# A change to a kernel

A Trainium2 kernel in raw Bass. Each change is traced through the code before it is run; then its result is given, and at the end why.

## The inputs

The reference program's inputs, by name, type and shape:

~~~text
x: float32 [625, 512]
src: int32 [10000]
dst: int32 [10000]
edge_attr_64: float32 [10000, 64]
edge_weight: float32 [10000]
node_vec1: float32 [625, 1]
L0_gnn_W_e: float32 [8, 512, 64]
L0_gnn_W_r: float32 [8, 512, 64]
L0_gnn_a: float32 [8, 320]
L0_ffn_w_gate: float32 [1408, 512]
L0_ffn_w_up: float32 [1408, 512]
L0_ffn_w_down: float32 [512, 1408]
L1_gnn_Wm: float32 [512, 256]
L1_gnn_bm: float32 [256]
L1_gnn_W1: float32 [512, 128]
L1_gnn_b1: float32 [128]
L1_gnn_gamma: float32 [128]
L1_gnn_beta: float32 [128]
L1_gnn_W2: float32 [128, 512]
L1_gnn_b2: float32 [512]
L1_ffn_gate_w: float32 [512, 8]
L1_ffn_W1: float32 [8, 512, 64]
L1_ffn_W2: float32 [8, 64, 512]
L1_ffn_W3: float32 [8, 512, 64]
L2_gnn_Ws: float32 [3, 576, 512]
L2_gnn_bs: float32 [3, 512]
L2_gnn_gammas: float32 [3, 512]
L2_gnn_betas: float32 [3, 512]
L2_ffn_Wg: float32 [512, 8]
L2_ffn_W1: float32 [8, 512, 64]
L2_ffn_b1: float32 [8, 64]
L2_ffn_W2: float32 [8, 64, 512]
L2_ffn_b2: float32 [8, 512]
L3_gnn_f_w1: float32 [64, 16]
L3_gnn_f_b1: float32 [16]
L3_gnn_f_w2: float32 [16, 16]
L3_gnn_f_b2: float32 [16]
L3_gnn_s1_w: float32 [4, 16, 512]
L3_gnn_s1_b: float32 [4, 512]
L3_gnn_b1_w: float32 [4, 16, 512]
L3_gnn_b1_b: float32 [4, 512]
L3_gnn_wq: float32 [4, 512, 512]
L3_gnn_bq: float32 [4, 512]
L3_gnn_wk: float32 [4, 512, 512]
L3_gnn_bk: float32 [4, 512]
L3_gnn_wv: float32 [4, 512, 512]
L3_gnn_bv: float32 [4, 512]
L3_gnn_wo: float32 [4, 512, 512]
L3_gnn_bo: float32 [4, 512]
L3_gnn_s2_w: float32 [4, 16, 512]
L3_gnn_s2_b: float32 [4, 512]
L3_gnn_b2_w: float32 [4, 16, 512]
L3_gnn_b2_b: float32 [4, 512]
L3_gnn_m_w1: float32 [4, 512, 512]
L3_gnn_m_b1: float32 [4, 512]
L3_gnn_m_w2: float32 [4, 512, 512]
L3_gnn_m_b2: float32 [4, 512]
L3_ffn_gate_w: float32 [8, 512]
L3_ffn_biases: float32 [8]
L3_ffn_w1: float32 [8, 512, 1024]
L3_ffn_w3: float32 [8, 512, 1024]
L3_ffn_w2: float32 [8, 1024, 512]
L3_ffn_sw1: float32 [512, 1024]
L3_ffn_sw3: float32 [512, 1024]
L3_ffn_sw2: float32 [1024, 512]
~~~

## The kernel

This version passes the check below. Parts that the changes do not touch are left out, as marked.

~~~python
from contextlib import ExitStack, contextmanager
import numpy as np
import concourse.bass as bass
from concourse import mybir
F32, F32R, BF16, I16, I32, U32 = (mybir.dt.float32, mybir.dt.float32r, mybir.dt.bfloat16,
                                  mybir.dt.int16, mybir.dt.int32, mybir.dt.uint32)
ALU, ACT, AX = mybir.AluOpType, mybir.ActivationFunctionType, mybir.AxisListType
N, E, D = 625, 10000, 512
P, NT = 125, 5
ET = E // P
GROUPS = ET // 4
CHUNKS = GROUPS // 2
PAIR_ROWS = 128 * 3053
K4 = D // 128
HEADS0, DH0 = 8, 64
# ... lines 16 to 19 left out
BANK = 512
# ... lines 21 to 23 left out
MARKS = ET // STEPS
# ... lines 25 to 44 left out
    def add(self, sem, n=1):
        self.count[sem.name] = self.count.get(sem.name, 0) + n
        return self.now(sem)
    def now(self, sem):
        c = self.count.get(sem.name, 0)
        if self.turn is None:
            return c
        return self.turn * self.per.get(sem.name, 0) + c
# ... lines 53 to 55 left out
        self.turn, self.per, before = turn, per, dict(self.count)
# ... lines 57 to 63 left out
SLOT_LOADS = (0, 2, 6, 11, SLOTS_X)
# ... lines 65 to 81 left out
def groups_of(u):
    return ([(j, c, WIDTHS[u]) for j in range(2) for c in range(K4)]
            + [(2, c, D) for c in range(WIDTHS[u] // 128)])
# ... lines 85 to 115 left out
def bcast(row, at, n, parts):
    return row[bass.ds(at, n)].partition_broadcast(parts)
class Slot:
    def __init__(self, ap, filled, taken):
        self.ap, self.filled, self.taken = ap, filled, taken
class Slots:
    def __init__(self, slots, tally):
        self.slots, self.tally, self.turn = slots, tally, {"T": 0, "W": 0, "N": 0}
    def next(self, kind):
        s = self.slots[kind][self.turn[kind] % 2]
        self.turn[kind] += 1
        first = self.tally.turn is None and self.tally.count.get(s.filled.name, 0) == 0
        before = None if first else self.tally.now(s.filled)
        return s, self.tally.add(s.filled), before
    def skip(self, **kinds):
        for kind, n in kinds.items():
            for _ in range(n):
                self.next(kind)
    def align(self):
        self.turn = {"T": 0, "W": 0, "N": 0}
def program(nc, a, out, loops):
    ctx = ExitStack()
    def sb(name, shape, dt=F32):
        return ctx.enter_context(nc.sbuf_tensor(name, shape, dt))
    def passing(name, shape, dt=F32):
        with nc.sbuf_tensor(name, shape, dt) as t:
            return t
    def sem(name):
        return ctx.enter_context(nc.semaphore(name))
# ... lines 145 to 148 left out
    y_slots = nc.dram_tensor("y_slots", [ROWS_A_SLOT * SLOTS_X, D], F32, kind="Internal").ap()
# ... lines 150 to 156 stand in the diff
        CNT = CNT_ROWS[0:P, :, :]
        MASK_FLAT = sb("MASK", [P, NT * N + 1], BF16)
        MASK = MASK_FLAT[:, 0:NT * N].rearrange("p (a b) -> p a b", a=NT)
        CWP = MASK_FLAT[:, 0:4 * ET].rearrange("p (e c) -> p e c", c=4)
        G_ROWS = sb("G", [128, NT, N])
        G = G_ROWS[0:P, :, :]
# ... lines 163 to 168 stand in the diff
        PC = sb("PC", [128, 3 * K4 * BLOCKS])
# ... lines 170 to 172 left out
        ONES = sb("ONES", [128, 128])
# ... lines 174 to 188 left out
        SIDX = sb("SIDX", [128, ET], U32)
        FS_ROWS = sb("FS", [128, 9 * ET])
        FS = FS_ROWS[0:P, :].rearrange("p (r e) -> p r e", r=9)
# ... lines 192 to 204 stand in the diff
        WG = sb("WG", [128, 3, K4, 8])
        BI = sb("BI", [P, 8])
# ... lines 207 to 218 stand in the diff
            MODR = passing("MODR", [128, 2, D], F32R)
        ctx.enter_context(nc.sbuf_tensor("AR_rest", [128, PR_ + R_END], F32))
        def view(at, parts, *shape, dt=F32):
            n = 1
            for s in shape:
                n *= s
            words = n if dt in (F32, I32, U32) else (n + 1) // 2
            v = AR[0:parts, at:at + words]
            if dt != F32:
                v = v.bitcast(dt)[:, 0:n]
            if len(shape) == 1:
                return v
            names = "abc"[:len(shape)]
            return v.rearrange(f"p ({' '.join(names)}) -> p {' '.join(names)}",
                               **{k: s for k, s in zip(names[1:], shape[1:])})
# ... lines 234 to 236 left out
        PT = view(PT_, P, NT, N)
        KT = view(KT_, 128, HEADS3, N)
        V = view(V_, P, NT, D)
# ... lines 240 to 245 stand in the diff
        THIRD = WR[:, 0, 2, :]
        SRC_ROWS, DST_ROWS = (THIRD[0:ET, P * i:P * (i + 1)].bitcast(I32) for i in range(2))
        WEIGHT_ROWS, KEYT, EXP_ROWS = (THIRD[0:ET, P * i:P * (i + 1)] for i in range(2, 5))
        V3 = THIRD[:, 640:1024].rearrange("p (c n) -> p c n", c=K4)
        FROM = [THIRD[0:P, 1024 + 250 * b:1274 + 250 * b].bitcast(BF16) for b in range(4)]
        Z = [WR[0:P, 0, 1, D * b:D * (b + 1)] for b in range(4)]
# ... lines 252 to 257 left out
        FIRST = WR[:, 0, 0, :]
        ERR = [FIRST[0:P, 256 * b:256 * (b + 1)].rearrange("p (a b) -> p a b", a=4) for b in range(2)]
        S1 = [FIRST[0:P, 512 + 256 * b:512 + 256 * (b + 1)].bitcast(BF16).rearrange(
            "p (a b) -> p a b", a=4) for b in range(PARTS)]
# ... lines 262 to 268 stand in the diff
        XGT = [MODW[:, b, :].rearrange("p (c n) -> p c n", c=K4) for b in range(2)]
        HTX = [MODW[:, 2 + b, :].rearrange("p (c n) -> p c n", c=K4) for b in range(2)]
# ... lines 271 to 279 left out
        SEAT = FS_ROWS[0:P, 456:456 + 2 * NT]
# ... lines 281 to 290 stand in the diff
        ROW = [view(PT_ + 1250 + 512 * b, P, D) for b in range(2)]
        MF = view(KT_, P, NT, 256)
        HB = view(V_, P, NT, 128)
        HBT = view(V_ + 640, 128, N)
# ... lines 295 to 297 left out
        EMR = view(PT_ + 1250, 64, N)
        ZC = view(PT_ + 1875, 16, N)
# ... lines 300 to 308 stand in the diff
            return WR[:, s, j, :].rearrange("p (c n) -> p c n", c=K4)[:, :, 0:n]
        PS = ctx.enter_context(nc.psum_tensor("PS", [128, 8 * BANK], F32))
        slots = {}
        for kind, at, size in (("T", 0, BANK), ("W", 2 * BANK, 2 * BANK), ("N", 6 * BANK, BANK)):
# ... lines 313 to 319 stand in the diff
        loaded = [sem("weights_in_0"), sem("weights_in_1")]
# ... lines 321 to 327 left out
        uv_ready, hr_split = sem("uv_ready"), sem("hr_split")
        ids_in = [sem(f"edge_ids_in_{b}") for b in range(2)]
        apart_ready, from_ready, hot_built = sem("apart_ready"), sem("from_ready"), sem("hot_built")
        diff_filled, diff_taken, score_ready = sem("diff_filled"), sem("diff_taken"), sem("score_ready")
        weighed_ready = sem("weighed_ready")
# ... lines 333 to 338 left out
        graph_filled, graph_taken = sem("graph_filled"), sem("graph_taken")
# ... lines 340 to 346 stand in the diff
        bent_ready, slope_ready, bend_ready = sem("bent_ready"), sem("slope_ready"), sem("bend_ready")
# ... lines 348 to 350 left out
        weights_summed, prob_ready = sem("weights_summed"), sem("prob_ready")
        relu_ready = sem("relu_ready")
        last_prob_ready, bias_added = sem("last_prob_ready"), sem("bias_added")
        absw_ready, kept_ready, quant_ready = sem("absw_ready"), sem("kept_ready"), sem("quant_ready")
# ... lines 355 to 381 left out
        def loads(sp):
# ... lines 383 to 388 left out
            def load(mats):
                k = batch[0]
                batch[0] += 1
                if k >= 2:
                    sp.wait_ge(weights_used, k - 1)
                for dst, src in mats:
                    sp.dma_start(dst, src).then_inc(loaded[k % 2], 16)
                    landed[k % 2] += 16
            def mat(s, j, name, at=None):
                src = a[name] if at is None else a[name][at]
                return WR[:, s, j, :], src
# ... lines 400 to 410 left out
            for b in range(2):
                sp.dma_start(pair_sums[b].rearrange("(p q) c -> p (q c)", p=128)
                             .rearrange("p (a q) -> p a q", a=2),
                             FLAT[1].unsqueeze(1).broadcast_to([128, 2, 3053])).then_inc(sums_cleared, 16)
            edge_ids(0)
            edge_ids(1)
            sp.dma_start(pair_scores.rearrange("(p q) h -> p (q h)", p=128)
                         .rearrange("p (a q) -> p a q", a=8),
                         FLAT[0].unsqueeze(1).broadcast_to([128, 8, 3053])).then_inc(scores_cleared, 16)
            load([mat(1, 0, "gate", 0), mat(1, 1, "up", 0), mat(1, 2, "down", 0)])
            sp.wait_ge(hr_split, NT)
# ... lines 422 to 424 left out
            for g in range(4, GROUPS + 1):
# ... lines 426 to 428 left out
                j = (g - 1) // 2
# ... lines 430 to 459 stand in the diff
                  (WR[:, 0, 2, 0:D], a["W2"])])
            load([mat(1, j, x) for j, x in enumerate(("e_W1", "e_W3", "e_W2"))])
# ... lines 462 to 471 left out
            def mlp_rows(i):
# ... lines 473 to 475 left out
                sp.dma_start(BR[0:P, 2, :], bcast(a["brow"], i * 3 * D + 2 * D, D, P)).then_inc(br2_in, 16)
            sp.dma_start(EMN, bcast(a["noise"], 0, N, 64)).then_inc(noise_in, 16)
# ... lines 478 to 520 left out
            def slot_rows(b):
                lo, hi = SLOT_LOADS[b], SLOT_LOADS[b + 1]
# ... lines 523 to 538 left out
        def _(sp):
# ... lines 540 to 545 left out
        def _(pe):
            n = Tally("pe")
            psum = Slots(slots, n)
            mm = nc.tensor.matmul
            def fill(kind):
                s, _, before = psum.next(kind)
                if before is not None:
                    pe.wait_ge(s.taken, before)
                return s
# ... lines 555 to 568 left out
            def tile(t):
                return slice(P * t, P * (t + 1))
            def turn_y(ready):
                for t in range(NT):
                    s = fill("T")
                    if ready is not None:
                        pe.wait_ge(ready, n.add(ready))
                    for c in range(K4):
                        last = nc.tensor.transpose(s.ap[:, P * c:P * (c + 1)],
                                                   Y[0:P, t, 128 * c:128 * (c + 1)], ID[0:P, 0:P])
                    last.then_inc(s.filled, 1)
                all_taken("T")
            def transpose_y():
                turn_y(y_ready)
            def all_taken(kinds):
                for kind in kinds:
                    for s in slots[kind]:
                        pe.wait_ge(s.taken, n.now(s.filled))
# ... lines 587 to 641 left out
            pe.wait_ge(uv_ready, 1)
# ... lines 643 to 648 left out
            s = fill("W")
# ... lines 650 to 662 stand in the diff
                    mm(PS[0:128, at:at + size], ZB[:, 0:128], ZB[:, 0:size], start=True,
# ... lines 664 to 669 left out
            def difference(m):
                g, j = divmod(m, 4)
                if j == 0:
                    pe.wait_ge(hot_built, NT * (g + 1))
# ... lines 674 to 682 stand in the diff
# ... lines 683 to 692 left out
            pe.wait_ge(hr_split, NT)
            for m in range(ET + 4):
# ... lines 695 to 698 left out
                if m >= 4:
# ... lines 700 to 723 stand in the diff
            def turn_head(k):
                pe.wait_ge(weights_summed, k + 1)
                if k:
                    pe.wait_ge(heads_taken, k)
                for c in range(NT):
                    last = nc.tensor.transpose(TURNED[:, c, 0:P], SP0[k % 4][:, tile(c)], ID[0:P, 0:P])
# ... lines 730 to 735 stand in the diff
            for k in range(HEADS_ALL):
# ... lines 737 to 742 stand in the diff
                    o = fill("N")
# ... lines 744 to 753 left out
            pe.wait_ge(raw_taken, HEADS_ALL)
            pe.wait_ge(heads_taken, HEADS_ALL)
# ... lines 756 to 950 left out
            def gate(k):
# ... lines 952 to 960 left out
            def up(k):
# ... lines 962 to 975 left out
            def down(k):
# ... lines 977 to 979 left out
                n, rows = sum_of(k), rows_of(k)
# ... lines 981 to 995 left out
            def ranks():
# ... lines 997 to 999 left out
                at = 7 * BANK
# ... lines 1001 to 1029 left out
        def _(act):
# ... lines 1031 to 1033 left out
            def take(kind):
                s, k, _ = psum.next(kind)
                act.wait_ge(s.filled, k)
                return s
            def tile(t):
                return slice(P * t, P * (t + 1))
            for rows, name in ((SRC_ROWS, "src_p"), (DST_ROWS, "dst_p"), (WEIGHT_ROWS, "edge_weight")):
# ... lines 1041 to 1048 stand in the diff
                   .then_inc(small_in, 16)
            act.dma_start(BI[:, :], bcast(a["biases"], 0, 8, P)).then_inc(small_in, 16)
# ... lines 1051 to 1060 left out
            s, k, _ = psum.next("N")
            act.wait_ge(s.taken, k)
            fn(EXP_ROWS, WEIGHT_ROWS, ACT.Exp, bias=SM[0:ET, 3:4]).then_inc(exp_ready, 1)
            n.add(exp_ready)
            psum.skip(N=2)
# ... lines 1066 to 1087 stand in the diff
                    act.wait_ge(ids_in[g // 2 % 2], 32 * (g // 4 + 1))
                if q >= 4:
                    act.wait_ge(from_ready, q - 3)
                fn(APART[q % 4], IDB[g // 2 % 2][0:P, 0, 500 * (g % 2):500 * (g % 2 + 1)], ACT.Abs,
                   bias=NODE[:, 1, k:k + 1]).then_inc(apart_ready, 1)
            def from_hot(q):
                act.wait_ge(apart_ready, q + 1)
                if q >= 4:
                    act.wait_ge(hot_built, q - 3)
                fn(FROM[q % 4], APART[q % 4], ACT.Relu, bias=1.0, scale=-1.0).then_inc(from_ready, 1)
            def magnitude(m):
                if not 0 <= m < ET:
                    return
                act.wait_ge(diff_filled, m + 1)
                if m >= 4:
                    act.wait_ge(score_ready, m - 3)
                fn(Z[m % 4], DIFF[m % 4], ACT.Abs).then_inc(diff_taken, 1)
# ... lines 1105 to 1107 left out
            for g in range(GROUPS):
                b = g % 2
                m = 4 * (g - 1)
                for k in range(NT):
# ... lines 1112 to 1115 left out
                    if k == 0:
# ... lines 1117 to 1119 left out
                        fn(S1[g % PARTS][:, :, 0:64], ER[g % 4], ACT.Copy).then_inc(high_ready, 1)
                    if k == 2:
                        act.wait_ge(edge_read, g + 1)
                        fn(S1[g % PARTS][:, :, 64:128], ERR[b], ACT.Copy).then_inc(middle_ready, 1)
                    if k == 4:
                        act.wait_ge(last_ready, g + 1)
                        fn(S2[g % PARTS][:, :, 0:64], ERR[b], ACT.Copy).then_inc(low_ready, 1)
                    if k in (1, 3, 4):
                        magnitude(m + (1, 3, 4).index(k))
# ... lines 1129 to 1134 stand in the diff
            done = [0]
            def quantized(u, late=False):
                def magnitudes(k):
                    j, c, width = groups[k]
# ... lines 1139 to 1146 stand in the diff
                for k, (j, c, width) in enumerate(groups):
                    if late:
                        yield
# ... lines 1150 to 1156 stand in the diff
                    if k == len(groups) - 1:
                        done[0] += len(groups)
# ... lines 1159 to 1195 stand in the diff
                if k + 3 < HEADS_ALL:
# ... lines 1197 to 1207 stand in the diff
                pass
            psum.skip(N=NT)
            for s in slots["N"]:
                act.wait_ge(s.filled, n.now(s.filled))
            psum.align()
            def ffn_unit(chunks=K4, scaled=False, between=lambda: None):
# ... lines 1214 to 1222 left out
                if scaled:
                    for t in range(NT):
                        s = take("T")
                        fn(CT8[:, tile(t)], s.ap[0:8, 0:P], ACT.Copy).then_inc(s.taken, 1)
# ... lines 1227 to 1247 left out
            for t in range(NT):
                s, k, _ = psum.next("N")
# ... lines 1250 to 1265 left out
            for t in range(NT):
                s, k, _ = psum.next("N")
# ... lines 1268 to 1292 left out
            with act.Fori(0, BLOCKS) as i, n.loop(i, BLOCKS, loops, "block"):
# ... lines 1294 to 1297 left out
                for h in range(HEADS3):
                    psum.skip(W=1)
                    s = take("W")
                    fn(KT[:, h, :], s.ap[:, 0:N], ACT.Identity,
                       bias=PC[:, bass.ds(i * 12 + 4 + h, 1)]).then_inc(s.taken, 1)
# ... lines 1303 to 1329 left out
                for m in range(K4):
                    s = take("W")
                    fn(HT[:, m, :], s.ap[:, 0:N], ACT.Relu,
                       bias=PC[:, bass.ds(i * 12 + 8 + m, 1)]).then_inc(s.taken, 1)
# ... lines 1334 to 1371 left out
        def _(pool):
# ... lines 1373 to 1401 left out
            def put_scores(m):
                pool.wait_ge(score_ready, m + 1)
# ... lines 1404 to 1415 left out
            def signed(u):
# ... lines 1417 to 1434 stand in the diff
                    inverse_roots([t - 1])
# ... lines 1436 to 1502 left out
        def _(dve):
# ... lines 1504 to 1506 left out
            def take(kind):
                s, k, _ = psum.next(kind)
                dve.wait_ge(s.filled, k)
                return s
            def step(ins):
                ins.then_inc(vector_step, 1)
                dve.wait_ge(vector_step, n.add(vector_step))
# ... lines 1514 to 1519 left out
            def tile(t):
                return slice(P * t, P * (t + 1))
# ... lines 1522 to 1585 left out
            def mark(i):
# ... lines 1587 to 1595 left out
                at = slice(MARKS * i, MARKS * (i + 1))
# ... lines 1597 to 1599 left out
            def total(i):
                at = slice(MARKS * i, MARKS * (i + 1))
# ... lines 1602 to 1604 left out
                v.tensor_scalar(CW[0:P, at, 0], found[:, :, 0], 1.0, None, ALU.add).then_inc(s.taken, 1)
                dve.wait_ge(s.taken, n.now(s.filled))
                v.tensor_tensor(CW[0:P, at, 1], FS[:, 5, at], FS[:, 0, at], ALU.add).then_inc(totals_ready, 1)
            for i in range(STEPS):
# ... lines 1609 to 1612 left out
                    continue
# ... lines 1614 to 1626 stand in the diff
                                     AX.X, ALU.add))
# ... lines 1628 to 1630 left out
            v.tensor_tensor(UV[:, :, 0:8], part[0], part[1], ALU.subtract).then_inc(uv_ready, 1)
# ... lines 1632 to 1635 left out
            v.tensor_tensor(REST, s.ap[0:96, 0:N], VROW[:, :], ALU.subtract).then_inc(s.taken, 1)
            dve.wait_ge(s.taken, n.now(s.filled))
            v.tensor_copy(VROW[32:64, :], REST[32:64, :])
# ... lines 1639 to 1645 stand in the diff
                    dve.wait_ge(ids_in[g // 2 % 2], 32 * (g // 4 + 1))
                dve.wait_ge(from_ready, q + 1)
                v.scalar_tensor_tensor(
                    HOT[g % 2][0:P, k, :], IDB[g // 2 % 2][0:P, 1, 500 * (g % 2):500 * (g % 2 + 1)],
# ... lines 1650 to 1656 stand in the diff
                    dve.wait_ge(scattered, 16 * (m - SCORES_AHEAD + 1))
                v.tensor_reduce(TS[0:P, m % SCORES_AHEAD, :], Z[m % 4].rearrange("p (h d) -> p h d", d=DH0),
                                AX.X, ALU.add).then_inc(score_ready, 1)
# ... lines 1660 to 1687 left out
            dve.wait_ge(apart_ready, 1)
# ... lines 1689 to 1694 stand in the diff
# ... lines 1695 to 1703 left out
# ... lines 1704 to 1725 stand in the diff
            def raw_scores(k):
                t, h = divmod(k, HEADS0)
                if h == 0:
                    dve.wait_ge(pairs_in[t % 2], 32 * (t // 2 + 1))
# ... lines 1730 to 1736 stand in the diff
            def shift(k):
                t, h = divmod(k, HEADS0)
                z = SH[:, t % 2, h, :]
                dve.wait_ge(raw_taken, k + 1)
# ... lines 1741 to 1744 left out
            def weighted(k):
                t, h = divmod(k, HEADS0)
                z = SP0[k % 4]
                dve.wait_ge(bend_ready, k + 1)
                dve.wait_ge(counted_ready, k + 1)
                v.tensor_tensor_reduce(out=z, in0=z, in1=BENT[k % 4], scale=1.0, scalar=0.0,
                                       op0=ALU.mult, op1=ALU.add, accum_out=HM[:, t % 2, 2, h:h + 1])\
                 .then_inc(weights_summed, 1)
            def add_heads(t):
                den = HM[:, t % 2, 3, :]
                dve.wait_ge(weights_summed, HEADS0 * (t + 1))
# ... lines 1756 to 1762 left out
                dve.wait_ge(s.taken, n.now(s.filled))
                step(v.tensor_tensor(X[0:P, t, :], X[0:P, t, :], y, ALU.add))
                stats(t, X[0:P, t, :])
# ... lines 1766 to 1771 stand in the diff
            weighted(0)
# ... lines 1773 to 1778 stand in the diff
                    weighted(k + 2)
                if k + 4 < NT * HEADS0:
# ... lines 1781 to 1787 stand in the diff
# ... lines 1788 to 1790 left out
            def ffn_unit(chunks=K4, scaled=None, scalar=None, after=None, between=lambda: None):
                for m in range(chunks):
                    s, k, _ = psum.next("W")
# ... lines 1794 to 1801 left out
                if scaled:
                    dve.wait_ge(b.taken, n.now(b.filled))
# ... lines 1804 to 2140 left out
def mat(w):
    return np.ascontiguousarray(w.reshape(K4, 128, -1).transpose(1, 0, 2)).reshape(128, -1)
# ... lines 2143 to 2219 left out
~~~

## The check

Each version is built for the chip and then run in the instruction-level simulator with its race detector on. The run must end, and the outputs must be finite and agree with the reference within bounds. A version can fail by a data race, a semaphore race, a deadlock, NaN or inf, wrong values, a read of memory that it has not written, or a refusal by the build. The simulator fills memory that was never written with NaN and refuses most reads of bytes that still belong to an earlier tile.

## Change 1, to the kernel above

~~~diff
--- before.py
+++ after.py
@@ -150,7 +150,10 @@
     with ctx:
         X = sb("X", [128, NT, D])
         Y = sb("Y", [128, NT, D])
-        XT = sb("XT", [128, K4, N])
+        HRT_LOW = passing("HRT_LOW", [128, 4, N + 1], F32R)
+        XT = sb("XT", [128, K4 * N + 4])[:, 0:K4 * N].rearrange("p (c n) -> p c n", c=K4)
+        with nc.sbuf_tensor("WR_left", [128, 2 * K4 * D], F32):
+            LEFT = passing("LEFT", [128, 2, 2, 4, P], F32R)
         WR = sb("WR", [128, 2, 3, K4 * D])
         XG = passing("XG", [128, SLOTS_X, D])
         CNT_ROWS = sb("CNT", [128, NT, N])
@@ -163,6 +166,8 @@
         EA1 = passing("EA1", [128, N])
         CONDR = sb("CONDR", [128, N], F32R)
         EA2 = sb("EA2", [128, N])
+        with nc.sbuf_tensor("MODW_high", [128, D], F32):
+            HRT_HIGH = passing("HRT_HIGH", [128, 4, N + 1], F32R)
         MODW = sb("MODW", [128, 4, D])
         BR = sb("BR", [128, 3, D])
         CS = sb("CS", [128, C_END])
@@ -192,13 +197,13 @@
         TS = sb("TS", [128, SCORES_AHEAD, HEADS0])
         CW = sb("CW", [128, ET, 2])
         NODE = sb("NODE", [P, 2, NT])
-        U8 = sb("U8", [P, NT, HEADS0])
+        U = sb("U", [P, NT, HEADS0])
         UP = sb("UP", [P, NT, HEADS0, 2])
         SH = sb("SH", [P, 2, HEADS0, 2])
         SLOPES = sb("SLOPES", [P, 2])
         BENT_SPARE = sb("BENT_SPARE", [P, N])
         VROW = sb("VROW", [96, N], BF16)
-        PRODUCT = sb("PRODUCT", [128, K4])
+        PRODUCT = sb("PRODUCT", [128, HEADS0])
         PICK = sb("PICK", [96, HEADS0], BF16)
         HM = sb("HM", [P, 2, 4, HEADS0])
         UV = sb("UV", [128, K4, 16])
@@ -207,12 +212,11 @@
         TWOS = sb("TWOS", [8, P])
         UVT = sb("UVT", [128, 3, 4 * HEADS0])
         HT_, XL_, PT_, KT_, V_, PR_ = 0, 2500, 5060, 8185, 10745, 13305
+        HR_ = 5072
         AR = passing("AR", [128, PR_ + R_END])
         HOT0 = passing("HOT0", [128, NT, 4 * P], F32R)
-        with nc.sbuf_tensor("AR_high", [128, 5072], F32):
-            HRH = passing("HRH", [128, NT, D], F32R)
-        with nc.sbuf_tensor("AR_low", [128, 7632], F32):
-            HRL = passing("HRL", [128, NT, D], F32R)
+        with nc.sbuf_tensor("AR_parts", [128, HR_], F32):
+            HR = passing("HR", [128, NT, HEADS0, 2, DH0], F32R)
         with nc.sbuf_tensor("AR_hot", [128, 10192], F32):
             HOT1 = passing("HOT1", [128, NT, 4 * P], F32R)
         with nc.sbuf_tensor("AR_blocks", [128, PR_ + NT * N], F32):
@@ -240,6 +244,7 @@
         PRB = view(PR_, P, NT, N)
         ROWS = view(PR_, P, R_END)
         HOT = [HOT0, HOT1]
+        HRF = view(HR_, P, NT, 2 * D)
         IDB = [view(12696 + 2000 * b, 128, 2, 1000, dt=I32) for b in range(2)]
         APART = [view(16696 + 250 * b, P, 4 * P, dt=BF16) for b in range(4)]
         SAME = [view(500 * b, P, MARKS, P, dt=BF16) for b in range(2)]
@@ -262,7 +267,12 @@
         S2 = [FIRST[0:P, 1280 + 132 * b:1280 + 132 * (b + 1)].bitcast(BF16).rearrange(
             "p (a b) -> p a b", a=4) for b in range(PARTS)]
         FLAT = [t[:, :, :].rearrange("p a b -> p (a b)")[:, 0:3053] for t in (CNT_ROWS, G_ROWS)]
-        SUMS_IN = [[view(12696 + 2500 * b + 1250 * j, P, N, 2) for j in range(2)] for b in range(2)]
+        SUMS_IN = [MODW[0:P, 1:4, :].rearrange("p a b -> p (a b)")[:, 0:2 * N].rearrange(
+            "p (q c) -> p q c", c=2), BR[0:P, :, :].rearrange("p a b -> p (a b)")[:, 0:2 * N].rearrange(
+            "p (q c) -> p q c", c=2)]
+        TWICE = BR[0:1, 1:3, :].rearrange("p a b -> p (a b)")
+        HRT = [r[:, h, :] for r in (HRT_LOW, HRT_HIGH) for h in range(4)]
+        SPREAD = WR[:, 0, 1, 0:1024].rearrange("p (h m) -> p h m", h=HEADS0)
         RING_W = [WR[:, 1 - h, j, :] for h in range(2) for j in range(3)] + [
             AR[:, K4 * D * r:K4 * D * (r + 1)] for r in range(RING - 6)]
         HID = [AR[:, K4 * D * (RING - 6) + D * b:K4 * D * (RING - 6) + D * (b + 1)] for b in range(2)]
@@ -281,10 +291,9 @@
         OWNER = FS_ROWS[:, 468:468 + SPARE]
         PIDX = ISRC[:, 0:2 * NT]
         WIDX = IDST_ROWS[:, 0:2 * SPARE].rearrange("p (u s) -> p u s", u=2)
-        TSC = [view(PT_ + 5000 * b, P, N * HEADS0) for b in range(2)]
+        TSC = [view(PT_ + 5000 * (1 - b), P, N * HEADS0) for b in range(2)]
         BENT = [view(PT_ + 12250, P, N), BENT_SPARE[:, :]] + [
             MASK_FLAT[:, 1250 * b:1250 * (b + 1)].bitcast(F32) for b in range(2)]
-        SCALED = [view(PT_ + 11250 + 500 * b, 128, K4, P) for b in range(2)]
         SP0 = [view(HT_ + 625 * b, P, N) for b in range(4)]
         PTS = [view(PT_ + 10000 + 625 * b, P, NT, P) for b in range(2)]
         SG = [view(PT_ + 625 * b, 128, N) for b in range(2)]
@@ -300,9 +309,11 @@
         COND4 = EA2
         CT8 = view(V_, 8, N)
         WTMP = view(HT_, 128, K4, D)
-        AW = [MODW[:, b, :] for b in range(2)]
-        SGN = [MODW[:, 2 + b, :] for b in range(2)]
-        SCL = [BR[:, 1 + b, :] for b in range(2)]
+        ROW0 = [FIRST[:, D * b:D * (b + 1)] for b in range(4)]
+        AW = [ROW0[0:2]] + 2 * [[MODW[:, b, :] for b in range(2)]]
+        SGN = [ROW0[2:4]] + 2 * [[MODW[:, 2 + b, :] for b in range(2)]]
+        SCL = [[WR[:, 0, 1, 1024 + D * b:1024 + D * (b + 1)] for b in range(2)]] + 2 * [
+            [BR[:, 1 + b, :] for b in range(2)]]
         ID = CS[:, C_ID:C_ID + 128]
         SEL = CS[0:8, C_SEL:C_SEL + D]
         def wm(s, j, n=D):
@@ -313,7 +324,7 @@
             slots[kind] = [Slot(PS[:, at + k * size:at + (k + 1) * size], sem(f"filled_{kind}{k}"),
                                 sem(f"taken_{kind}{k}")) for k in range(2)]
         DIFF = [PS[0:P, BANK * b:BANK * b + D] for b in (0, 1, 6, 7)]
-        RAW = PS[0:P, 2 * BANK:2 * BANK + N]
+        RAW = PS[0:P, 2 * BANK:2 * BANK + N + 1]
         TURNED = PS[0:P, 4 * BANK:4 * BANK + 640].rearrange("p (c n) -> p c n", c=NT)
         x_in, consts_in, index_in, arow_in, small_in = map(sem, (
             "x_in", "consts_in", "index_in", "arow_in", "small_in"))
@@ -340,7 +351,7 @@
         high_ready, middle_ready, low_ready = sem("high_ready"), sem("middle_ready"), sem("low_ready")
         last_ready = sem("last_ready")
         edge_read = sem("edge_read")
-        sums_in = [sem("pair_sums_in_0"), sem("pair_sums_in_1")]
+        sums_in = sem("pair_sums_in")
         sums_merged = sem("sums_merged")
         pairs_in = [sem("pair_scores_in_0"), sem("pair_scores_in_1")]
         scaled_ready, raw_filled, raw_taken = sem("scaled_ready"), sem("raw_filled"), sem("raw_taken")
@@ -430,30 +441,31 @@
                 if g % 2 and 2 <= j < CHUNKS:
                     sp.wait_ge(hot_built, 5 * 2 * (j - 1))
                     edge_ids(j)
-            sp.wait_ge(hot_built, 5 * GROUPS)
             for b in range(2):
                 sp.wait_ge(sums_scattered[b], 16 * ET // 2)
             for t in range(NT):
-                if t >= 2:
-                    sp.wait_ge(sums_merged, t - 1)
+                if t:
+                    sp.wait_ge(sums_merged, t)
                 for b in range(2):
                     for lo, hi in zip(WIDE_ROWS, WIDE_ROWS[1:]):
-                        sp.dma_start(SUMS_IN[t % 2][b][lo:hi].rearrange("p q c -> p (q c)"),
+                        sp.dma_start(SUMS_IN[b][lo:hi].rearrange("p q c -> p (q c)"),
                                      pair_sums[b][N * (P * t + lo):N * (P * t + hi), :].rearrange(
-                                         "(p q) c -> p (q c)", q=N)).then_inc(sums_in[t % 2], 16)
+                                         "(p q) c -> p (q c)", q=N)).then_inc(sums_in, 16)
             def scores_of(t):
                 for lo, hi in zip(WIDE_ROWS, WIDE_ROWS[1:]):
                     sp.dma_start(TSC[t % 2][lo:hi], pair_scores[N * (P * t + lo):N * (P * t + hi), :].rearrange(
                         "(p q) h -> p (q h)", q=N)).then_inc(pairs_in[t % 2], 16)
+            sp.wait_ge(diff_filled, ET)
             sp.wait_ge(scattered, 16 * ET)
+            scores_of(0)
             sp.wait_ge(graph_taken, 1)
-            scores_of(0)
-            sp.wait_ge(sums_merged, NT)
             scores_of(1)
-            load([mat(0, 0, "gate", 1), mat(0, 1, "up", 1), mat(0, 2, "down", 1)])
             for t in range(2, NT):
                 sp.wait_ge(raw_taken, HEADS0 * (t - 1))
                 scores_of(t)
+            sp.wait_ge(raw_filled, HEADS0 * NT)
+            sp.wait_ge(quant_ready, len(groups_of(0)))
+            load([mat(0, 0, "gate", 1), mat(0, 1, "up", 1), mat(0, 2, "down", 1)])
             load([mat(1, 0, "gate", 2), mat(1, 1, "up", 2), mat(1, 2, "down", 2)])
             sp.dma_start(ROWS, bcast(a["rows"], 0, R_END, P)).then_inc(rows_in, 16)
             load([(WR[:, 0, 0, 0:K4 * 256], a["Wm"]), (WR[:, 0, 1, 0:K4 * 128], a["W1"]),
@@ -650,13 +662,12 @@
             wide(s, 96, K4, lambda k: V3[:, k, :], lambda k: XT[:, k, :])
             weights_done()
             s = fill("N")
-            pe.wait_ge(arow_in, 32)
-            for c in range(K4):
-                last = mm(s.ap[:, c:c + 1], MODW[0:1, 3, 128 * c:128 * (c + 1)], ONES[0:1, 0:1],
+            pe.wait_ge(arow_in, 80)
+            for h in range(HEADS0):
+                last = mm(s.ap[:, h:h + 1], TWICE[:, 128 * h:128 * (h + 1)], ONES[0:1, 0:1],
                           start=True, stop=True)
             last.then_inc(s.filled, 1)
             all_taken("N")
-            turn_y(None)
             ea = [(2 * BANK, MAIN), (3 * BANK, TAIL), (4 * BANK, MAIN), (5 * BANK, TAIL)]
             def zero(banks):
                 for at, size in banks:
@@ -674,9 +685,9 @@
                 if m >= 4:
                     pe.wait_ge(diff_taken, m - 3)
                 for k in range(NT):
-                    for half in (HRH, HRL):
-                        last = mm(DIFF[m % 4], HOT[g % 2][0:P, k, tile(j)], half[0:P, k, :],
-                                  start=(k == 0 and half is HRH), stop=(k == NT - 1 and half is HRL))
+                    for b in range(2):
+                        last = mm(DIFF[m % 4], HOT[g % 2][0:P, k, tile(j)], HR[0:P, k, :, b, :],
+                                  start=(k == 0 and b == 0), stop=(k == NT - 1 and b == 1))
                 last.then_inc(diff_filled, 1)
             def edge_sums(e):
                 g, j = divmod(e, 4)
@@ -700,24 +711,47 @@
                     edge_sums(m - 4)
             close(ea)
             pe.wait_ge(diff_taken, ET)
+            for t in range(NT):
+                for q in range(2):
+                    s = fill("T")
+                    for h in range(4 * q, 4 * q + 4):
+                        last = nc.tensor.transpose(s.ap[:, P * (h % 4):P * (h % 4 + 1)],
+                                                   HRF[:, t, 128 * h:128 * (h + 1)], ID[0:P, 0:P])
+                    last.then_inc(s.filled, 1)
+            all_taken("T")
             pe.wait_ge(graph_taken, 1)
             def quantized(u):
                 for k, (j, c, width) in enumerate(groups_of(u)):
                     g = fill("T")
                     pe.wait_ge(absw_ready, n.add(absw_ready))
-                    mm(g.ap[:, 0:width], ONES[:, :], AW[k % 2][:, 0:width], start=True, stop=True)\
+                    mm(g.ap[:, 0:width], ONES[:, :], AW[u][k % 2][:, 0:width], start=True, stop=True)\
                         .then_inc(g.filled, 1)
                     yield
+            left_at = []
+            def left(u):
+                if u == 0:
+                    pe.wait_ge(uv_ready, 3)
+                if u >= 2 * NT:
+                    return
+                t, q = divmod(u, 2)
+                s = fill("T")
+                for h in range(4):
+                    last = mm(s.ap[:, P * h:P * (h + 1)], SPREAD[:, 4 * q + h, :],
+                              HRT[4 * q + h][:, tile(t)].bitcast(F32), start=True, stop=True)
+                last.then_inc(s.filled, 1)
+                left_at.append((s, n.now(s.filled)))
             def raw(k):
-                t, h = divmod(k, HEADS0)
+                u, h = divmod(k, 4)
                 if h == 0:
-                    pe.wait_ge(scaled_ready, t + 1)
+                    s, at = left_at[u]
+                    pe.wait_ge(s.taken, at)
                 if k:
                     pe.wait_ge(raw_taken, k)
-                half = slice(DH0 * (h % 2), DH0 * (h % 2 + 1))
+                h = k % HEADS0
                 for c0, c1 in ((0, MAIN), (MAIN, N)):
-                    mm(RAW[:, c0:c1], SCALED[t % 2][half, h // 2, :], XT[half, h // 2, c0:c1],
-                       start=True, stop=False)
+                    for b in range(2):
+                        mm(RAW[:, c0:(c1 + 1) // 2 * 2], LEFT[:, u % 2, b, h % 4, :],
+                           HRT[h][:, c0:(c1 + 1) // 2 * 2], start=(b == 0), stop=False)
                     last = mm(RAW[:, c0:c1], PICK[:, h:h + 1].broadcast_to([96, P]), VROW[:, c0:c1],
                               start=False, stop=True)
                 last.then_inc(raw_filled, 1)
@@ -730,6 +764,8 @@
                 last.then_inc(heads_turned, 1)
             HEADS_ALL = NT * HEADS0
             ahead = quantized(0)
+            left(0)
+            left(1)
             for k in range(4):
                 raw(k)
             turn_head(0)
@@ -737,6 +773,8 @@
                 h = k % HEADS0
                 if k + 4 < HEADS_ALL:
                     raw(k + 4)
+                if k % 4 == 1:
+                    left((k + 7) // 4)
                 if k + 1 < HEADS_ALL:
                     turn_head(k + 1)
                 if h == 0:
@@ -1041,8 +1079,12 @@
                 act.dma_start(rows, a[name].rearrange("p e -> (p e)").rearrange("(m q) -> m q", q=P))\
                    .then_inc(index_in, 16)
             act.dma_start(IDST[:, :], a["dst_p"].bitcast(U32)).then_inc(index_in, 16)
-            act.dma_start(MODW[:, :, :], bcast(a["arow"], 0, 4 * D, 128).rearrange(
-                "p (a b) -> p a b", a=4)).then_inc(arow_in, 16)
+            act.dma_start(MODW[:, 1:3, :], bcast(a["arow"], 0, 2 * D, 128).rearrange(
+                "p (a b) -> p a b", a=2)).then_inc(arow_in, 16)
+            act.dma_start(MODW[:, 0, :], bcast(a["arow"], 2 * D, D, 128)).then_inc(arow_in, 16)
+            for b in range(2):
+                act.dma_start(TWICE.rearrange("p (h b d) -> p h b d", h=HEADS0, b=2)[:, :, b, :],
+                              bcast(a["arow"], 3 * D, D, 1).rearrange("p (h d) -> p h d", d=DH0))                   .then_inc(arow_in, 16)
             act.dma_start(BR[:, 0, :], bcast(a["arow"], 4 * D, D, 128)).then_inc(arow_in, 16)
             for j in range(3):
                 act.dma_start(WG[:, j], a[f"gate_{j}"].rearrange("p (c n) -> p c n", c=K4))\
@@ -1066,22 +1108,17 @@
             transpose_y()
             for t in range(NT):
                 s = take("N")
-                fn(HRH[0:P, t, :], s.ap[0:P, :], ACT.Copy)
+                fn(HR[0:P, t, :, 0, :], s.ap[0:P, :].rearrange("p (h d) -> p h d", d=DH0), ACT.Copy)
                 fn(Y[0:P, t, :], s.ap[0:P, :], ACT.Copy).then_inc(s.taken, 1)
             for t in range(NT):
                 s = take("N")
                 fn(HE[:, t, :], s.ap[0:P, :], ACT.Copy).then_inc(s.taken, 1)
             psum.skip(T=ET // 4, W=STEPS + 1)
             s = take("N")
-            fn(U8[:, :, :], s.ap[0:P, 0:8 * NT].rearrange("p (t h) -> p t h", t=NT), ACT.Copy, scale=0.8)\
+            fn(U[:, :, :], s.ap[0:P, 0:8 * NT].rearrange("p (t h) -> p t h", t=NT), ACT.Copy)\
                 .then_inc(s.taken, 1)
             s = take("N")
-            fn(PRODUCT[:, :], s.ap[:, 0:K4], ACT.Copy).then_inc(s.taken, 1)
-            act.wait_ge(s.taken, n.now(s.filled))
-            for t in range(NT):
-                s = take("T")
-                fn(XT[:, :, tile(t)], s.ap[:, 0:4 * P].rearrange("p (c n) -> p c n", c=K4), ACT.Copy)\
-                    .then_inc(s.taken, 1)
+            fn(PRODUCT[:, :], s.ap[:, 0:HEADS0], ACT.Copy).then_inc(s.taken, 1)
             def apart(q):
                 g, k = divmod(q, NT)
                 if k == 0 and g % 2 == 0:
@@ -1129,6 +1166,14 @@
                 magnitude(m + 3)
             for m in range(ET - 4, ET):
                 magnitude(m)
+            act.wait_ge(sums_merged, NT)
+            for t in range(NT):
+                for rows in (HRT_LOW, HRT_HIGH):
+                    s = take("T")
+                    if t == 0:
+                        fn(rows[:, :, N:N + 1], s.ap[:, 0:4].unsqueeze(2), ACT.Copy, scale=0.0)
+                    fn(rows[:, :, tile(t)], s.ap[:, 0:4 * P].rearrange("p (h n) -> p h n", h=4), ACT.Copy)\
+                        .then_inc(s.taken, 1)
             act.wait_ge(graph_filled, 1)
             fn(EA1[:, :], PS[:, 2 * BANK:2 * BANK + N], ACT.Copy)
             fn(EA2[0:65, :], PS[0:65, 4 * BANK:4 * BANK + N], ACT.Copy).then_inc(graph_taken, 1)
@@ -1139,8 +1184,8 @@
                     if done[0] + k >= 2:
                         act.wait_ge(quant_ready, done[0] + k - 1)
                     w = wm((u + 1) % 2, j)[:, c, 0:width]
-                    fn(AW[k % 2][:, 0:width], w, ACT.Abs).then_inc(absw_ready, 1)
-                    fn(SGN[k % 2][:, 0:width], w, ACT.Sign)
+                    fn(AW[u][k % 2][:, 0:width], w, ACT.Abs).then_inc(absw_ready, 1)
+                    fn(SGN[u][k % 2][:, 0:width], w, ACT.Sign)
                 groups = groups_of(u)
                 act.wait_ge(loaded[(u + 1) % 2], n.now(loaded[(u + 1) % 2]) + 48)
                 magnitudes(0)
@@ -1150,7 +1195,7 @@
                     elif k + 1 < len(groups):
                         magnitudes(k + 1)
                     s = take("T")
-                    fn(SCL[k % 2][:, 0:width], s.ap[:, 0:width], ACT.Copy, bias=1e-5, scale=1.0 / 128)\
+                    fn(SCL[u][k % 2][:, 0:width], s.ap[:, 0:width], ACT.Copy, bias=1e-5, scale=1.0 / 128)\
                         .then_inc(s.taken, 1)
                     if late and k + 1 < len(groups):
                         magnitudes(k + 1)
@@ -1159,37 +1204,31 @@
                     if not late:
                         yield
             n.add(loaded[0], 32)
-            def scaled(t):
-                if t == 0:
-                    act.wait_ge(sums_merged, NT)
-                if t >= 2:
-                    act.wait_ge(raw_filled, HEADS0 * (t - 1))
-                for c in range(K4):
-                    last = fn(SCALED[t % 2][:, c, :], XT[:, c, tile(t)], ACT.Copy, scale=PRODUCT[:, c:c + 1])
-                last.then_inc(scaled_ready, 1)
-            def bent(k):
-                t, h = divmod(k, HEADS0)
-                act.wait_ge(raw_taken, k + 1)
-                if k >= 4:
-                    act.wait_ge(weights_summed, k - 3)
-                fn(BENT[k % 4], SP0[k % 4], ACT.Relu, bias=U8[:, t, h:h + 1], scale=0.8)\
-                    .then_inc(bent_ready, 1)
+            def left(u):
+                if u >= 2 * NT:
+                    return
+                s = take("T")
+                if u == 0:
+                    act.wait_ge(hot_built, NT * GROUPS)
+                if u >= 2:
+                    act.wait_ge(raw_filled, 4 * (u - 1))
+                fn(LEFT[:, u % 2, 0, :, :], s.ap[:, 0:4 * P].rearrange("p (h n) -> p h n", h=4), ACT.Copy)\
+                    .then_inc(scaled_ready, 1)
             def exp_scores(k):
                 t, h = divmod(k, HEADS0)
                 act.wait_ge(negmax_ready, n.add(negmax_ready))
                 act.wait_ge(bent_ready, k + 1)
                 fn(SP0[k % 4], SP0[k % 4], ACT.Exp, bias=SH[:, t % 2, h, 0:1], scale=0.2).then_inc(slope_ready, 1)
-                fn(BENT[k % 4], BENT[k % 4], ACT.Exp, bias=SH[:, t % 2, h, 1:2]).then_inc(bend_ready, 1)
+                fn(BENT[k % 4], BENT[k % 4], ACT.Exp, bias=SH[:, t % 2, h, 1:2], scale=0.8).then_inc(bend_ready, 1)
             def turned_head(k):
                 act.wait_ge(heads_turned, k + 1)
                 fn(PTS[k % 2], TURNED[:, :, 0:P], ACT.Copy).then_inc(heads_taken, 1)
             HEADS_ALL = NT * HEADS0
-            scaled(0)
-            scaled(1)
-            for k in range(4):
-                bent(k)
-                if k:
-                    exp_scores(k - 1)
+            left(0)
+            left(1)
+            for k in range(3):
+                exp_scores(k)
+            act.wait_ge(uv_ready, 3)
             ahead = quantized(0, late=True)
             turned_head(0)
             for k in range(HEADS_ALL):
@@ -1197,11 +1236,8 @@
                     exp_scores(k + 3)
                 if k + 1 < HEADS_ALL:
                     turned_head(k + 1)
-                if k + 4 < HEADS_ALL:
-                    bent(k + 4)
-                t, h = divmod(k, HEADS0)
-                if h == 0 and 1 <= t < NT - 1:
-                    scaled(t + 1)
+                if k % 4 == 2:
+                    left((k + 6) // 4)
                 if k == 2 or (k % 3 == 0 and k):
                     next(ahead, None)
             for _ in ahead:
@@ -1417,18 +1453,29 @@
                 for k, (j, c, width) in enumerate(groups_of(u)):
                     w = wm((u + 1) % 2, j)[:, c, 0:width]
                     pool.wait_ge(kept_ready, n.add(kept_ready))
-                    g.tensor_tensor(w, SCL[k % 2][:, 0:width], SGN[k % 2][:, 0:width], ALU.mult)\
+                    g.tensor_tensor(w, SCL[u][k % 2][:, 0:width], SGN[u][k % 2][:, 0:width], ALU.mult)\
                      .then_inc(quant_ready, 1)
                     yield
+            def bent(k):
+                t, h = divmod(k, HEADS0)
+                pool.wait_ge(raw_taken, k + 1)
+                if k >= 4:
+                    pool.wait_ge(weights_summed, k - 3)
+                g.tensor_scalar(BENT[k % 4], SP0[k % 4], U[:, t, h:h + 1], 0.0, ALU.add, ALU.max)\
+                 .then_inc(bent_ready, 1)
             def counted(k):
                 pool.wait_ge(slope_ready, k + 1)
                 g.tensor_tensor(SP0[k % 4], SP0[k % 4], CNT[:, k // HEADS0, :], ALU.mult).then_inc(counted_ready, 1)
             pool.wait_ge(sums_merged, NT)
             ahead = signed(0)
-            for k in range(3):
-                counted(k)
+            for k in range(4):
+                bent(k)
+                if k:
+                    counted(k - 1)
             for k in range(NT * HEADS0):
                 t, h = divmod(k, HEADS0)
+                if k + 4 < NT * HEADS0:
+                    bent(k + 4)
                 if k + 3 < NT * HEADS0:
                     counted(k + 3)
                 if h == 2 and t:
@@ -1614,13 +1661,14 @@
                 t = i - NT
                 s, k, _ = psum.next("N")
                 dve.wait_ge(s.taken, k)
-                v.tensor_tensor(HRL[0:P, t, :], Y[0:P, t, :], HRH[0:P, t, :].bitcast(F32), ALU.subtract)\
-                 .then_inc(hr_split, 1)
+                parts = HRF[:, t, :].rearrange("p (h b d) -> p h b d", h=HEADS0, b=2)
+                v.tensor_tensor(HR[0:P, t, :, 1, :], Y[0:P, t, :].rearrange("p (h d) -> p h d", d=DH0),
+                                parts[:, :, 0, :], ALU.subtract).then_inc(hr_split, 1)
             total(STEPS - 1)
             psum.skip(N=NT)
-            dve.wait_ge(arow_in, 32)
+            dve.wait_ge(arow_in, 80)
             dve.wait_ge(loaded[0], 32)
-            for k, (w, r) in enumerate(((0, MODW[:, 0, :]), (1, BR[:, 0, :]), (0, MODW[:, 1, :]))):
+            for k, (w, r) in enumerate(((0, MODW[:, 1, :]), (1, BR[:, 0, :]), (0, MODW[:, 2, :]))):
                 step(v.tensor_tensor(WTMP, wm(0, w), r.unsqueeze(1).broadcast_to([128, K4, D]),
                                      ALU.mult))
                 step(v.tensor_reduce(UVT[:, k, :], WTMP.rearrange("p c (h d) -> p (c h) d", d=DH0),
@@ -1639,7 +1687,6 @@
             step(v.tensor_copy(VROW[64:96, :], REST[64:96, :]))
             step(v.tensor_tensor(REST[64:96, :], REST[64:96, :], VROW[64:96, :], ALU.subtract))
             v.tensor_copy(VROW[64:96, :], REST[64:96, :])
-            psum.skip(T=NT)
             def hot(q):
                 g, k = divmod(q, NT)
                 if k == 0 and g % 2 == 0:
@@ -1650,7 +1697,7 @@
                     NODE[:, 0, k:k + 1], FROM[q % 4], ALU.is_equal, ALU.subtract).then_inc(hot_built, 1)
             def weighed(m):
                 dve.wait_ge(diff_taken, m + 1)
-                v.tensor_tensor(Z[m % 4], Z[m % 4], MODW[0:P, 2, :], ALU.mult).then_inc(weighed_ready, 1)
+                v.tensor_tensor(Z[m % 4], Z[m % 4], MODW[0:P, 0, :], ALU.mult).then_inc(weighed_ready, 1)
             def scored(m):
                 dve.wait_ge(weighed_ready, m + 1)
                 if m >= SCORES_AHEAD:
@@ -1689,6 +1736,13 @@
             for b in range(PARTS):
                 v.memset(S2[b][:, :, 64:65], 1.0)
             v.memset(ZB, 0.0)
+            def merge(t):
+                if not 0 <= t < NT:
+                    return
+                dve.wait_ge(sums_in, 64 * (t + 1))
+                one, two = SUMS_IN
+                v.tensor_tensor(CNT[:, t, :], one[:, :, 0], two[:, :, 0], ALU.add)
+                v.tensor_tensor(G[:, t, :], one[:, :, 1], two[:, :, 1], ALU.add).then_inc(sums_merged, 1)
             for g in range(GROUPS + 1):
                 m = 4 * (g - 1)
                 hots(g, (0, 1))
@@ -1704,22 +1758,33 @@
                 onehot(m + 2)
                 tile_scores(m + 3)
                 onehot(m + 3)
+                merge(g - (GROUPS + 1 - NT))
             tile_scores(ET)
-            for t in range(NT):
-                dve.wait_ge(sums_in[t % 2], 64 * (t // 2 + 1))
-                one, two = SUMS_IN[t % 2]
-                v.tensor_tensor(CNT[:, t, :], one[:, :, 0], two[:, :, 0], ALU.add)
-                v.tensor_tensor(G[:, t, :], one[:, :, 1], two[:, :, 1], ALU.add).then_inc(sums_merged, 1)
-            dve.wait_ge(sums_merged, NT)
+            dve.wait_ge(score_ready, ET)
             v.memset(SLOPES[:, 0:1], -0.2)
             v.memset(SLOPES[:, 1:2], -0.8)
             v.memset(UP[:, :, :, 0:1], 0.0)
-            step(v.tensor_scalar(UP[:, :, :, 1], U8[:, :, :], -1.0, None, ALU.mult))
+            step(v.tensor_scalar(UP[:, :, :, 1], U[:, :, :], -0.8, None, ALU.mult))
+            for lo in (0, DH0):
+                rows = slice(lo, lo + DH0)
+                v.tensor_tensor(
+                    SPREAD[rows, :, :].rearrange("p h (b d) -> p h b d", b=2),
+                    ID[rows, rows].unsqueeze(1).unsqueeze(1).broadcast_to([DH0, HEADS0, 2, DH0]),
+                    PRODUCT[rows, :].unsqueeze(2).unsqueeze(3).broadcast_to([DH0, HEADS0, 2, DH0]),
+                    ALU.mult).then_inc(uv_ready, 1)
+            psum.skip(T=2 * NT)
+            def left(u):
+                if u >= 2 * NT:
+                    return
+                s, _, _ = psum.next("T")
+                dve.wait_ge(scaled_ready, u + 1)
+                v.tensor_tensor(LEFT[:, u % 2, 1, :, :], s.ap[:, 0:4 * P].rearrange("p (h n) -> p h n", h=4),
+                                LEFT[:, u % 2, 0, :, :].bitcast(F32), ALU.subtract).then_inc(s.taken, 1)
             def quantized(u):
                 for k, (j, c, width) in enumerate(groups_of(u)):
                     s = psum.next("T")
                     dve.wait_ge(s[0].taken, s[1])
-                    w, z = AW[k % 2][:, 0:width], SCL[k % 2][:, 0:width]
+                    w, z = AW[u][k % 2][:, 0:width], SCL[u][k % 2][:, 0:width]
                     step(v.scalar_tensor_tensor(w, w, 2.0, z, ALU.mult, ALU.is_gt))
                     v.tensor_tensor(z, z, w, ALU.mult).then_inc(kept_ready, 1)
                     yield
@@ -1730,7 +1795,7 @@
                 dve.wait_ge(raw_filled, k + 1)
                 if k >= 4:
                     dve.wait_ge(heads_turned, k - 3)
-                v.tensor_tensor_reduce(out=SP0[k % 4], in0=RAW,
+                v.tensor_tensor_reduce(out=SP0[k % 4], in0=RAW[:, 0:N],
                                        in1=TSC[t % 2].rearrange("p (d h) -> p d h", h=HEADS0)[:, :, h],
                                        scale=1.0, scalar=-1.0e28, op0=ALU.add, op1=ALU.max,
                                        accum_out=HM[:, t % 2, 0, h:h + 1]).then_inc(raw_taken, 1)
@@ -1766,6 +1831,8 @@
                 if t:
                     norm_y(t - 1)
             ahead = quantized(0)
+            left(0)
+            left(1)
             for k in range(4):
                 raw_scores(k)
                 shift(k)
@@ -1773,6 +1840,8 @@
             weighted(1)
             for k in range(NT * HEADS0):
                 t, h = divmod(k, HEADS0)
+                if k % 4 == 3:
+                    left((k + 5) // 4)
                 if k + 4 < NT * HEADS0:
                     raw_scores(k + 4)
                 if k + 2 < NT * HEADS0:
@@ -1781,7 +1850,7 @@
                     shift(k + 4)
                 if h == 2 and t:
                     add_heads(t - 1)
-                if k % 3 == 2 and k >= 5:
+                if k % 3 == 1 and k >= 4:
                     next(ahead, None)
             for _ in ahead:
                 pass
~~~

### Trace

**Step 1. Hunks in order.**
- SBUF layout: `HRT_LOW` [128,4,626] lies under `XT` (now 2504 words). `LEFT` lies under `WR` at word 4096. `HRT_HIGH` lies under `MODW`/`BR` from word 512.
- `U8` becomes `U`, and `PRODUCT` grows to 8 columns. `HRH`/`HRL` become one interleaved `HR` at AR word `HR_ = 5072`, with fp32 view `HRF`.
- `SUMS_IN` moves to `MODW[1:4]` and `BR`. `TWICE`, `HRT`, `SPREAD` are new. The `TSC` halves are swapped and `SCALED` is removed. `AW`, `SGN`, `SCL` are indexed by u.
- `RAW` gains a column, and `sums_in` becomes one semaphore.
- SP: the `hot_built` wait is removed, `scores_of(0)` moves before the `graph_taken` wait, and the weight load moves later.
- PE: `PRODUCT` from `TWICE`, ten transposes groups of `HRF`, `left(u)`, new `raw`.
- ACT: split arow loads, copies into `HRT`, `left`; `bent` is removed.
- Pool: gains `bent`.
- DVE: `merge` inside the main loop, `SPREAD`, `left`, quantized moved to k%3==1.

**Step 2. arow.** `MODW[:, 1:3]` takes arow 0:1024 and `MODW[:, 0]` takes 1024:1536. `TWICE` takes two copies of 1536:2048, and `BR[:, 0]` the next row. That is five DMAs, 80, and both PE and DVE wait for 80. The DVE pairs are now `MODW[:,1]`, `BR[:,0]`, `MODW[:,2]`, and `weighed` uses `MODW[0:P,0]`. The contents follow the moves.

**Step 3. The algebra.** A transpose of `HRF[:, t, 128*h:128*(h+1)]` puts the high part on rows 0-63 and the low part on rows 64-127. `SPREAD[p, h, (b d)]` is PRODUCT[p,h] on p mod 64 = d, so `left` gives product times (high+low) on both halves. `raw` then contracts 128 rows with high and low. `RAW` receives 626 columns, the pad column of `HRT` is written at t=0 with scale 0.0, and only 0:N is read. For bent, max(z+U,0) followed by Exp with scale 0.8 equals the old relu(0.8z+0.8U), and `UP` becomes -0.8U. The values agree.

**Step 4. Does `merge` at g=16..20 overwrite or deadlock?** GROUPS is 20, so the offset is 16. The SP id wait at g=19 has j=9 and needs `hot_built` 80, which is reached by the end of DVE g=15. The sum scatters in Pool and SP lines 426-428 are left out, so whether any of them waits on a later DVE group cannot be read. In the printed lines, `sums_in` 64*(t+1) matches two sources times 16 times the number of row pieces implied by the former constant. SP waits `sums_merged` t before refilling, so the single buffer is safe. `MODW[1:3]` and `TWICE` are finished with before hots begin recycling HOT after PE's differences.

**Step 5. Ring T order.**
- ACT: L0 L1, L2 at k=2, g0 at 3, L3 and g1 at 6, g2 at 9, L4 at 10, g3 at 12, L5 at 14.
- DVE: L2 at 3, g0 at 4, L3 and g1 at 7, g2 at 10, L4 at 11, g3 at 13, L5 at 15.

Both sequences are identical, through L9 then g9. PE fills L2 at 1, L3 at 5, L4 at 9, L5 at 13; its `next(ahead)` line is hidden, and k%3==2 would match. The write of `LEFT[u%2]` waits `raw_filled` 4*(u-1), exactly the four heads of u-2. `raw(8)` at PE k=4 needs L2 taken, at DVE k=3, which needs ACT k=2 and only `raw_filled` 4. No cycle appears here.

**Step 6. Reused WR.** `SPREAD` covers Z[0], Z[1], and DVE waits `score_ready` ET first. ACT's `SCL[0]` covers Z[2], Z[3] after `uv_ready` 3 (1+2). `LEFT` covers `FROM`, and ACT waits `hot_built` 100. `ROW0` covers ERR/S1/S2, and ACT waits `graph_filled`. The weight load waits `raw_filled` 40 and `quant_ready` for all groups of unit 0. These are ordered. `HRT_HIGH` covers `SUMS_IN`; ACT waits `sums_merged` NT.

**Step 7. AR addresses.** Do the moved `TSC` halves touch live data? `HR` holds 5*8*2*64 = 5120 words, at AR words 5072 to 10192. `TSC[b] = view(PT_ + 5000 * (1 - b), P, N * HEADS0)` with PT_ = 5060 gives TSC[0] = 10060..15060 and TSC[1] = 5060..10060. So TSC[0] overlaps the last 132 words of `HR`. In `HRF` t=4 begins at 5072+4096 = 9168; h=6 is 9936..10064 and h=7 is 10064..10192. The overlap is four words of h=6 and all of h=7, in partitions 0..124.

**Step 8. Who orders that overlap?** The writer is `scores_of(0)`, a DMA issued from SP after `sp.wait_ge(diff_filled, ET)` and `sp.wait_ge(scattered, 16 * ET)`. It fills all 5000 words of each row. The late reader is PE's t=4, q=1 transpose of `HRF[:, t, 128*h:...]` for h = 6, 7, issued after `pe.wait_ge(diff_taken, ET)`, that is, after `diff_filled` has reached 80. Its T fills also wait for ACT, which first waits `sums_merged` NT. SP waits for nothing that these transposes or their ACT copies raise; `diff_filled` ET covers the matmul reads only. `scattered` follows from scores, whose chain is diff, magnitude, weighed, reduce, Pool scatter, with no transpose in it. In the other direction PE does not wait for `pairs_in` before transposing.

**Step 9. Could the next wait cover it?** `sp.wait_ge(graph_taken, 1)` would: ACT raises it after all ten T takes. It stands after `scores_of(0)` and protects only `scores_of(1)`. A DMA into SBUF runs on its own ports, as the Trainium skill's SBUF page describes, and here only a semaphore wait could order this one, issued from SP, with PE's transposes. The pair is unordered. If the DMA lands early, head 7 at t=4 is built from scores.

**Step 10. Remaining places.** Pool `bent` has SBUF operands only. `BENT[0]` (17310..17935) overlaps APART up to 17696, and its first write follows `raw_taken`, which follows ACT's `left`. TSC[0] over HOT1 and IDB: PE is covered by `diff_filled` ET, and the DVE reads precede those matmuls.

**Step 11. Weighing.** The certain fault on printed lines is the unordered DMA write of TSC[0] words 10060..10192 against PE's last transposes of `HR`. The hidden Pool scatter order and PE `next` leave a lesser chance of deadlock. The forecast is that the race detector reports an SBUF race there.

Verdict before the run: it fails with a data race (chance of passing: 7 in 100).

### Result

The version read memory that it had not written, or went out of bounds.

~~~text
RuntimeError: Attempt to read data for sbuf tensor AR (id: 63) accessed memory that's potentially conflicting with
  - HR (line 141, 
~~~

## Trying a fix

The message, cut after `(line 141, `, refuses a read through `AR` because of `HR`; line 141 is the allocation inside `passing`. ACT writes the high parts through `HR`, but the change's `HRF = view(HR_, P, NT, 2 * D)` is a view of tensor `AR` at word 5072. The DVE subtraction reads `parts` from it, and PE's transposes read it later, so bytes owned by `HR` are read under another tensor's name. A repair is to make `HRF` a view of `HR`, which mends all three uses; other printed F32R readers already bitcast their own tensor. Separately, steps 7 to 9 found `TSC[0]` overwriting words 10060 to 10192 of `HR` with no order after the last transposes; waiting for `graph_taken` before `scores_of(0)` mends that.

~~~diff
--- before.py
+++ after.py
@@ -245,5 +245,5 @@
         ROWS = view(PR_, P, R_END)
         HOT = [HOT0, HOT1]
-        HRF = view(HR_, P, NT, 2 * D)
+        HRF = HR[0:P, :, :, :, :].rearrange("p t h b d -> p t (h b d)").bitcast(F32)
         IDB = [view(12696 + 2000 * b, 128, 2, 1000, dt=I32) for b in range(2)]
         APART = [view(16696 + 250 * b, P, 4 * P, dt=BF16) for b in range(4)]
@@ -458,6 +458,6 @@
             sp.wait_ge(diff_filled, ET)
             sp.wait_ge(scattered, 16 * ET)
+            sp.wait_ge(graph_taken, 1)
             scores_of(0)
-            sp.wait_ge(graph_taken, 1)
             scores_of(1)
             for t in range(2, NT):
~~~

`HRF` keeps its shape and addresses but now names the tensor that ACT and DVE wrote. ACT raises `graph_taken` after taking all ten transposes, so both score loads follow the last read of `HR`; nothing before that count needs a score load, hence no new cycle. The risks are a rearrange or bitcast that the build dislikes on five dimensions, and faults hidden until now: a left-out Pool scatter order against `merge`, or PE's left-out `next(ahead)` line. Chance of passing: 70 in 100.

The patched version passed the check.

The run confirms that, with both hunks in, the version passes on the simulator; it was not run on a chip. The `HRF` hunk moves no byte and only meets the checker's ownership rule. The `scores_of(0)` hunk removes the race of steps 7 to 9, though no run tested it alone. It gives up the change's early score load and also waits for the `EA1` and `EA2` copies. By the printed addresses, starting `TSC[0]` at word 10192, with `PTS` moved up, would take it off `HR`; left-out lines may use the words it moves onto. The first try says "all three uses", but two printed reads use `HRF`. It says "other printed F32R readers already bitcast their own tensor", but the matmuls in `raw` read `LEFT` and `HRT` without a bitcast, each under its own name.

## Why change 1 failed

Two rules decide this case. The first is the simulator's, shown by its message: bytes are to be read through the tensor that owns them, and most reads at an equal address under another name are refused. Before the change, `HRH[0:P, t, :].bitcast(F32)` kept to it. On this count only the checker objects, since the repair moves no byte.

The second is that a DMA which overwrites bytes must be ordered after an engine's last read of them by a wait or an explicit drain. Before the change, `scores_of(0)` stood after the `graph_taken` wait, and nothing transposed the split rows after the edge loop. There a chip could be harmed: an early load would put scores into head 7 and into the last four words of head 6 at t = 4.

The trace in hindsight. Step 3 is right in its algebra but incomplete. It took "A transpose of `HRF[:, t, 128*h:128*(h+1)]`" as a read of the high and low parts and never asked under which name the bytes were written. The diff showed it: ScalarE writes `HR[0:P, t, :, 0, :]`, `HRF` is a view of `AR`, and the removed line read `HRH[0:P, t, :].bitcast(F32)` under the writer's own name.

Steps 7 to 9 hold on recount: TSC[0] spans 10060 to 15060, `HR` ends at 10192, and `scores_of(0)` waits for nothing raised after the transposes. That race is a real second fault, but no run reported it. The patched version does not have it, because `scores_of(0)` now follows the `graph_taken` wait that step 9 names. Step 11, and the verdict with it, erred in forecasting that race as what the run would report. DVE's read of `HRF` stands before the edge loop.

To carry over. When a change adds a view of one tensor over bytes written through another tensor placed on the same memory, check for each read that it uses the writer's tensor, with a bitcast where the dtype has to differ; for most reads equal addresses do not satisfy this simulator.
